# A change to a kernel

A Trainium2 kernel in raw Bass. Each change is traced through the code before it is run; then its result is given, and at the end why.

## The inputs

From the reference program:

~~~python
kernel_name = 'mk_adj_ffn_d1_adj_r2_1f863c'
_drawn_inputs = setup_inputs
def setup_inputs(seed: int=0):
    np.random.seed(seed)
    _w = jnp.asarray
    def _rec_inputs():
        import jax
        import jax.numpy as jnp
        _gk = jax.random.key(seed)
        x = -0.0002928 + 1 * jax.random.normal(jax.random.fold_in(_gk, 1), (32, 256, 256), jnp.float32)
        _a = jax.random.bernoulli(jax.random.fold_in(_gk, 2), 0.0625, (256, 256))
        adj = _a.astype(jnp.int32)
        return (x, adj)
    x, adj = _rec_inputs()
    def _L0_gnn_setup():
        import jax, jax.numpy as jnp
        import numpy as np
        D_MODEL = 256
        NUM_HEADS = 8
        D_HEAD = D_MODEL // NUM_HEADS
        B, N = (4, 1024)
        key = jax.random.key(seed)
        ks = jax.random.split(key, 10)
        s = 1.0 / np.sqrt(D_MODEL)
        inp = {'h': jax.random.normal(ks[0], (B, N, D_MODEL), dtype=jnp.float32), 'adj': jax.random.randint(ks[1], (N, N), 0, 2, dtype=jnp.int32), 'Wq': jax.random.uniform(ks[2], (D_MODEL, D_MODEL), jnp.float32, -s, s), 'bq': jax.random.uniform(ks[3], (D_MODEL,), jnp.float32, -s, s), 'Wk': jax.random.uniform(ks[4], (D_MODEL, D_MODEL), jnp.float32, -s, s), 'bk': jax.random.uniform(ks[5], (D_MODEL,), jnp.float32, -s, s), 'Wv': jax.random.uniform(ks[6], (D_MODEL, D_MODEL), jnp.float32, -s, s), 'bv': jax.random.uniform(ks[7], (D_MODEL,), jnp.float32, -s, s), 'Wo': jax.random.uniform(ks[8], (D_MODEL, D_MODEL), jnp.float32, -s, s), 'bo': jax.random.uniform(ks[9], (D_MODEL,), jnp.float32, -s, s)}
        return inp
    _L0_gnn_all = _L0_gnn_setup()
    _L0_gnn_in = {k: v for k, v in _L0_gnn_all.items() if k in ('Wq', 'bq', 'Wk', 'bk', 'Wv', 'bv', 'Wo', 'bo')}
    del _L0_gnn_all
    def _L0_ffn_setup():
        import jax, jax.numpy as jnp
        import numpy as np
        NEXPERTS = 16
        key = jax.random.key(seed)
        k1, k2, k3, k4 = jax.random.split(key, 4)
        B, S, D = (4, 1024, 256)
        E, Sets, F = (16, 4, 32)
        scale = 0.02
        return {'x': jax.random.normal(k1, (B, S, D), dtype=jnp.float32), 'controller': jax.random.normal(k2, (D, E, Sets), dtype=jnp.float32) * scale, 'f1': jax.random.normal(k3, (D, E, Sets, F), dtype=jnp.float32) * scale, 'f2': jax.random.normal(k4, (E, Sets, F, D), dtype=jnp.float32) * scale}
    _L0_ffn_all = _L0_ffn_setup()
    _L0_ffn_in = {k: v for k, v in _L0_ffn_all.items() if k in ('controller', 'f1', 'f2')}
    del _L0_ffn_all
    return {'x': x, 'adj': adj, 'L0_gnn_Wq': _L0_gnn_in['Wq'], 'L0_gnn_bq': _L0_gnn_in['bq'], 'L0_gnn_Wk': _L0_gnn_in['Wk'], 'L0_gnn_bk': _L0_gnn_in['bk'], 'L0_gnn_Wv': _L0_gnn_in['Wv'], 'L0_gnn_bv': _L0_gnn_in['bv'], 'L0_gnn_Wo': _L0_gnn_in['Wo'], 'L0_gnn_bo': _L0_gnn_in['bo'], 'L0_ffn_controller': _L0_ffn_in['controller'], 'L0_ffn_f1': _L0_ffn_in['f1'], 'L0_ffn_f2': _L0_ffn_in['f2']}
def setup_inputs(seed=0):
    import zlib
    import numpy as np
    out = dict(_drawn_inputs(seed))
    spreads = {}
    factors = {'L0_gnn_bq': 28.886, 'L0_gnn_bk': 64.0, 'L0_gnn_bv': 2.804}
    for name, (base, spread) in spreads.items():
        noise = np.random.default_rng([zlib.crc32(name.encode()), seed]).standard_normal(out[name].shape)
        drawn = base * np.exp(spread * noise) if base else spread * noise
        out[name] = jnp.asarray(drawn.astype(out[name].dtype))
    for name, factor in factors.items():
        out[name] = (out[name] * factor).astype(out[name].dtype)
    return out
~~~

## The kernel

This version passes the check below. Parts that the changes do not touch are left out, as marked.

~~~python
from contextlib import ExitStack
import numpy as np
import concourse.bass as bass
from concourse import mybir
F32 = mybir.dt.float32
F32R = mybir.dt.float32r
BF16 = mybir.dt.bfloat16
I32 = mybir.dt.int32
ALU = mybir.AluOpType
ACT = mybir.ActivationFunctionType
AX = mybir.AxisListType
P = 128
# ... lines 13 to 16 left out
T = 16
def gnn_moe_kernel(nc, x, adj, Wq, bq, Wk, bk, Wv, bv, Wo, bo, controller, f1, f2, out):
    B, N, D = x.shape
    DH = D // HEADS
    KT = D // P
    QT = N // P
# ... lines 23 to 26 left out
    TILES = B * N // P
    ES = controller.shape[1] * controller.shape[2]
    F = f1.shape[3]
    CT = 16
    CHUNKS = TILES // CT
    UT = 4
    UNITS = CT // UT
    GPT = P // T
# ... lines 35 to 41 stand in the diff
    scratch = nc.dram_tensor("scratch", (CHUNKS * CG, ES * D), F32, kind="Internal").ap()
    def by_group(c, q):
        rows = slice(c * CG, c * CG + CG) if isinstance(c, int) else bass.ds(c * CG, CG)
        return scratch[rows, 4 * q * D:4 * (q + 1) * D]
    def by_expert(c, tile):
        first = c * CG + GPT * tile
        rows = slice(first, first + GPT) if isinstance(c, int) else bass.ds(first, GPT)
        return scratch[rows, :].rearrange("(c two) (e d) -> (two e) c d", two=2, d=D)
    xt = x.rearrange("b (t p) d -> p (b t) d", p=P)
    ot = out.rearrange("b (t p) d -> p (b t) d", p=P)
    with ExitStack() as ctx:
        def sb(name, shape, dt=F32):
            return ctx.enter_context(nc.sbuf_tensor(name, shape, dt))
        def sem(name):
            return ctx.enter_context(nc.semaphore(name))
# ... lines 57 to 63 left out
        mv = sb("mv", [P, 2 * QT, 2])
# ... lines 65 to 79 left out
        def place(name, shape, dt=F32):
            v = nc.alloc_sbuf_tensor_at(name, shape, dt, offset=at[0])
            at[0] += int(np.prod(shape[1:])) * (2 if dt == BF16 else 4)
            return v
# ... lines 84 to 102 left out
        XS = place("XS", [P, KT, ES, CG])
        h2 = place("h2", [P, 2, UT, D])
        h2T = place("h2T", [P, KT, UT * P])
        LT = h2T[:, 0, :]
        permT = place("permT", [P, CT * P])
        inner = h2T[:, :, :].rearrange("p k (b g) -> p (k b) g", g=CG)
        stage = place("stage", [P, SLOTS, 4, D])
        XRlast = nc.alloc_sbuf_tensor_at("XRlast", [P, CT, 4, D], F32, offset=floor)
# ... lines 111 to 117 stand in the diff
        S = bank[0:3]
        PTb = bank[4:6]
        Ob = bank[6]
        M = (bank[7], bank[3])
# ... lines 122 to 125 left out
        zeroed = sem("zeroed")
# ... lines 127 to 152 left out
        wo_ready = sem("wo_ready")
        res_done = sem("res_done")
        h2_done = sem("h2_done")
# ... lines 156 to 162 stand in the diff
        in_ready = sem("in_ready")
        in_dve, in_act = sem("in_dve"), sem("in_act")
# ... lines 165 to 171 stand in the diff
        block = ctx.enter_context(nc.Block())
        def in_loop(n):
            return not isinstance(n, int)
        def batches(eng, body):
            body(0, 0, False)
            body(1, 1, False)
            with eng.Fori(1, B // 2 - 1) as i:
                for par in range(2):
                    body(i * 2 + par, par, False)
            body(B - 2, 0, False)
            body(B - 1, 1, True)
        def xbatch(v, b):
            return v[:, b * QT:b * QT + QT, :] if isinstance(b, int) else v[:, bass.ds(b * QT, QT), :]
        def xtile(i):
            return X1[:, i, :] if isinstance(i, int) else X1[:, bass.ds(i, 1), :].rearrange("p o d -> p (o d)")
        def prev(b):
# ... lines 188 to 202 stand in the diff
            return 4 + 2 * ((2 * q + hf) % PAIRS_OF_BANKS) if (2 * q + hf) % PAIRS_OF_BANKS < 2 else 2
        def products(q, hf):
            b = first_bank(q, hf)
            return stage[:, q % SLOTS, 2 * hf:2 * hf + 2, :], banks[:, b:b + 2, 0:D]
# ... lines 207 to 211 left out
        def _(sp):
            for k, W in enumerate((Wq, Wk, Wv, Wo)):
                sp.dma_start(wtmp[:, 2 * k:2 * k + 2, :], W.rearrange("(t p) i -> p t i", p=P)).then_inc(w_in, 16)
            sp.dma_start(adjs, adj.rearrange("(t p) k -> p t k", p=P)).then_inc(w_in, 16)
            def load_x(b, par):
                if in_loop(b) or (b - par) * 8 > 0:
                    sp.wait_ge(x_in[par], (b - par) * 8)
                sp.dma_start(xbatch(X1, b), xbatch(xt, b)).then_inc(x_in[par], 16)
            def stack_parts(b, par):
                sp.wait_ge(q_saved, b + 1)
                sp.wait_ge(k_saved, b + 1)
                for j in range(HPG):
                    src = parts[32 * j:32 * j + 32, :, :, :].rearrange("p s g n -> p s (g n)")
# ... lines 225 to 238 left out
            sp.dma_start(f1s[:, :, :, :], f1.rearrange("(t p) e s f -> p t (e s) f", p=P)).then_inc(ffn_in, 16)
            for half in range(2):
                sp.dma_start(ctl[:, :, half, :], controller.rearrange("(t p) e s -> p t (e s)", p=P)).then_inc(ffn_in, 16)
            sp.dma_start(f2s[:, :, :], f2.rearrange("e s f d -> (e s f) d").rearrange("(q p) d -> p q d", p=P))\
              .then_inc(ffn_in, 16)
            def move(c, q):
                n = c * QUADS + q
                sp.wait_ge(st_dve, n + 1)
                sp.wait_ge(st_act, n + 1)
# ... lines 248 to 260 stand in the diff
                tiles = slice(2 * n, 2 * n + 2) if isinstance(n, int) else bass.ds(n * 2, 2)
                sp.dma_start(ot[:, tiles, :], X1[:, tiles, :]).then_inc(out_done, 16)
# ... lines 263 to 274 stand in the diff
                sp.wait_ge(m, CHUNKS * uses_of_slot(i) * 16)
            for i in range(4):
                rows = slice((CHUNKS - 1) * CG + 4 * GPT * i, (CHUNKS - 1) * CG + 4 * GPT * (i + 1))
                sp.dma_start(XRlast[:, 4 * i:4 * i + 4, :, :].rearrange("p t j d -> p (t j) d"),
# ... lines 279 to 282 left out
            sp.wait_ge(out_done, CHUNKS * (CT // 2) * 16)
        @block.gpsimd
        def _(pool):
            nc.gpsimd.memset(ident[:, :], 0.0).then_inc(consts, 1)
# ... lines 287 to 293 stand in the diff
                nc.gpsimd.memset(tie[:, 0, t:t + 1], float(values[t])).then_inc(zeroed, 1)
            pool.wait_ge(bias_done, 1)
            def add_bo(b, par, last):
# ... lines 297 to 300 left out
            def keep(c, u):
                n = c * UNITS + u
                pool.wait_ge(perm_done, n + 1)
                if in_loop(c) or (c - 1) * (CT // 2) + 2 * u + 2 > 0:
                    pool.wait_ge(sc_ready, (c - 1) * (CT // 2) + 2 * u + 2)
# ... lines 306 to 313 left out
        def _(pe):
# ... lines 315 to 328 left out
            def h_transpose(b):
                pe.wait_ge(ln_done, b + 1)
                if in_loop(b) or b > 0:
                    pe.wait_ge(v_saved, b)
                for t in range(QT):
                    for k in range(KT):
                        last = nc.tensor.transpose(M[0][:, k * N + t * P:k * N + t * P + P],
                                                   hn[:, t, k * P:k * P + P], ident[:, :])
                last.then_inc(hT_ready, 1)
# ... lines 338 to 343 left out
            def q_project(b):
                pe.wait_ge(hT_saved, b + 1)
                if isinstance(b, int) and b < 3:
                    if in_loop(b) or b > 0:
                        pe.wait_ge(q_saved, b)
                else:
                    if in_loop(b) or b - 2 > 0:
                        pe.wait_ge(res_done, b - 2)
                project(0, M[1], q_ready)
            def k_project(b):
                pe.wait_ge(hT_saved, b + 1)
                project(1, M[0], k_ready)
# ... lines 356 to 362 left out
            def scores(b, par, n):
                pr, t = divmod(n, 2)
                if pr < 2 and t == 0:
                    pe.wait_ge(stacked[par][pr], 128 * (b // 2 + 1) if isinstance(b, int) else (b - par) * 64 + 128)
                before = n - 3 if n > 2 else (-2, -1, -3)[n]
                if in_loop(b) or b * 8 + before + 1 > 0:
                    pe.wait_ge(max_done, b * 8 + before + 1)
# ... lines 370 to 375 left out
            def p_transpose(b, h):
                pr = h // 2
                if h % 2 == 0:
                    pe.wait_ge(exp_done, b * 8 + 2 * pr + 2)
                if in_loop(b) or b * 4 + pr > 0:
                    pe.wait_ge((pt_dve, pt_act)[h % 2], b * 4 + pr)
                for k in range(QT):
                    for t in range(QT):
                        last = nc.tensor.transpose(PTb[h % 2][:, k * N + t * P:k * N + t * P + P],
                                                   Ps[:, pr % 2, t, h % 2, k * P:k * P + P], ident[:, :])
                last.then_inc(pt_ready, 1)
            def pv(b, par, g):
# ... lines 388 to 400 left out
            def r_transpose(b, last):
# ... lines 402 to 422 left out
            k_project(0)
            v_project(0)
            h_transpose(1)
            def batch(b, par, last):
# ... lines 427 to 462 stand in the diff
            pv(B - 1, 1, 1)
# ... lines 464 to 470 stand in the diff
                for k in range(KT):
                    for t in range(UT):
                        last = nc.tensor.transpose(bank[k][:, t * P:t * P + P],
                                                   h2[:, par, t, k * P:k * P + P], ident[:, :])
                last.then_inc(h2T_ready, 1)
# ... lines 476 to 513 stand in the diff
                    pe.wait_ge((in_act, in_dve)[q % 2], c * per + before + 1)
                for k in range(KT):
                    for j in range(4):
                        last = nc.tensor.matmul(bank[q % 2][32 * j:32 * j + 32, 0:CG],
                                                f1s[:, k, 4 * q + j, :], XS[:, k, 4 * q + j, :],
                                                start=(k == 0), stop=(k == KT - 1))
                last.then_inc(in_ready, 1)
            def contract(c, q):
# ... lines 522 to 533 stand in the diff
                    for j in (2 * hf, 2 * hf + 1):
                        r = slice(32 * j, 32 * j + 32)
                        last = nc.tensor.matmul(bank[first_bank(q, hf) + j % 2][:, 0:D], inner[r, q % INNERS, :],
                                                f2s[r, q, :], start=True, stop=True)
                    last.then_inc(f2_ready, 1)
            def scatter_last(s):
                if s % 2 == 0:
                    pe.wait_ge(last_in[s // 2], 16)
                if s == 0:
                    pe.wait_ge(kept, CHUNKS * UNITS)
                if s > 3:
                    pe.wait_ge(fin_done, (CHUNKS - 1) * (CT // 2) + s - 3)
                for tt in range(2):
                    for j in range(4):
                        pr = (2 * s + tt) * 4 + j
# ... lines 549 to 551 left out
                last.then_inc(sc_ready, 1)
            def scatter(c, s):
                n = c * (CT // 2) + s
                if s == 0:
                    pe.wait_ge(kept, (c + 1) * UNITS)
# ... lines 557 to 588 stand in the diff
                        expand(c, q + 1)
                    contract(c, q)
            unit_transpose(0, 0)
# ... lines 592 to 606 left out
        def _(act):
            for t, b in ((bqs, bq), (bks, bk), (bvs, bv)):
                act.dma_start(t[:, :], b.rearrange("(g p) -> p g", p=P), allow_slow_non_contiguous=True).then_inc(w_in, 16)
            act.dma_start(bob[:, :, :], bo.partition_broadcast(P).unsqueeze(1).broadcast_to([P, 2, D])).then_inc(w_in, 16)
            act.wait_ge(w_in, 16 * 9)
            nc.scalar.mul(bqs[:, :], bqs[:, :], -SCALE).then_inc(act_chain, 1)
            for k in range(4):
                act.wait_ge(wt_ready, k + 1)
                nc.scalar.mul(WT[:, k, :, :], bank[k][:, :], -SCALE if k == 0 else 1.0).then_inc(wt_saved, 1)
            act.wait_ge(act_chain, 1)
            def save_hT(b):
                act.wait_ge(hT_ready, b + 1)
                nc.scalar.copy(hT[:, :, :], M[0][:, :]).then_inc(hT_saved, 1)
            def apply_norm(b, par):
                c = QT * par
                act.wait_ge(root_done, b + 1)
                if in_loop(b) or b > 0:
                    act.wait_ge(hT_ready, b)
                for t in range(QT):
                    last = nc.scalar.activation(hn[:, t, :], xtile(b * QT + t), ACT.Identity,
                                                bias=shift[:, c + t:c + t + 1], scale=root[:, 1, c + t:c + t + 1])
                last.then_inc(ln_done, 1)
            def save_v(b, par):
                act.wait_ge(v_ready, b + 1)
# ... lines 631 to 637 stand in the diff
                for g in range(G):
                    last = nc.scalar.activation(parts[:, 2 * which, g, :], M[1 - which][:, g * N:g * N + N], ACT.Identity,
                                                bias=bias[:, g:g + 1])
# ... lines 641 to 645 left out
            def save_k(b, par):
                save_high(b, par, 1, k_ready, bks, k_high)
            def exps(b, n):
                pr, t = divmod(n, 2)
                if n == 0:
                    if in_loop(b) or b > 0:
                        act.wait_ge(rexp_done, b)
                act.wait_ge(max_done, b * 8 + n + 1)
                for h in range(2):
                    last = nc.scalar.activation(Ps[:, pr % 2, t, h, :], Ps[:, pr % 2, t, h, :],
                                                ACT.Exp, bias=nmax[:, pr % 2, t, h:h + 1], scale=-1.0,
                                                accum_out=sums[:, 2 * pr + h, t:t + 1])
                last.then_inc(exp_done, 1)
            def save_pt(b, h):
                act.wait_ge(pt_ready, b * 8 + h + 1)
                if in_loop(b) or 2 * b + h // 4 - 1 > 0:
                    act.wait_ge(pv_ready, 2 * b + h // 4 - 1)
                nc.scalar.copy(PTs[:, h, :], PTb[h % 2][:, :]).then_inc(pt_act, 1)
            def save_rbc(b):
                act.wait_ge(rbc_ready, b + 1)
                nc.scalar.copy(rbc[:, :, :], M[1][:, :]).then_inc(rbc_saved, 1)
# ... lines 667 to 669 left out
            save_k(0, 0)
            save_v(0, 0)
            apply_norm(1, 1)
            save_hT(1)
# ... lines 674 to 704 stand in the diff
            def save_h2T(n):
                act.wait_ge(h2T_ready, n + 1)
                if in_loop(n) or n > 0:
                    act.wait_ge(perm_done, n)
# ... lines 709 to 736 stand in the diff
                    if q >= INNERS:
                        act.wait_ge(f2_ready, (c * QUADS + q - INNERS) * 2 + 2)
                    nc.scalar.activation(inner[:, q % INNERS, :], bank[q % 2][:, 0:CG], ACT.Relu).then_inc(in_act, 1)
                save_inner(0)
                for q in range(QUADS):
                    if q + 1 < QUADS and (q + 1) % 2 == 0:
                        save_inner(q + 1)
                    act.wait_ge(f2_ready, (c * QUADS + q) * 2 + 2)
                    s = q % SLOTS
# ... lines 746 to 755 stand in the diff
            with act.Fori(1, CHUNKS - 1) as c:
                for u in range(UNITS):
# ... lines 758 to 763 left out
        def _(dve):
# ... lines 765 to 775 left out
            nc.vector.tensor_copy(bvx, bvs[:, :].unsqueeze(2).broadcast_to([P, KT, P])).then_inc(setup_dve, 1)
            dve.wait_ge(bias_ready, 1)
            nc.vector.tensor_tensor(bob[:, :, :], bob[:, :, :],
                                    bank[4][:, 0:D].unsqueeze(1).broadcast_to([P, 2, D]), ALU.add).then_inc(bias_done, 1)
# ... lines 780 to 796 left out
            ROOT_STEPS = 11
# ... lines 798 to 800 left out
            def sums_of(b):
                for half in range(2):
                    dve.wait_ge(x_in[half], (b // 2) * 16 + 16 if isinstance(b, int) else b * 8 + 16)
                mark(nc.vector.memset(newt[:, :], 0.0))
                for t in range(2 * QT):
                    last = nc.vector.bn_stats(stats[:, t, :], xtile(b * QT + t))
                mark(last)
            def mean_variance(dst, tiles):
                chain_wait()
                nc.vector.memset(newt[:, :], 0.0)
                for t in range(tiles):
                    last = nc.vector.bn_aggr(dst[:, t, :], stats[:, t, :])
                mark(last)
            def step(i, b):
                chain_wait()
                if i == 1:
                    if in_loop(b) or b > 0:
                        dve.wait_ge(ln_done, b)
                if i < ROOT_STEPS:
                    mark(root_step(i, 2 * QT, mv[:, :, 1]))
                else:
                    nc.vector.scalar_tensor_tensor(shift[:, :], mv[:, :, 0], -1.0, root[:, 1, 0:2 * QT], ALU.mult, ALU.mult)\
                        .then_inc(root_done, 2)
            def save_low(b, which, g):
                if g == 0:
                    dve.wait_ge((q_high, k_high)[which], b + 1)
                low = nc.vector.scalar_tensor_tensor(parts[:, 2 * which + 1, g, :], M[1 - which][:, g * N:g * N + N],
                                                     (bqs, bks)[which][:, g:g + 1],
                                                     parts[:, 2 * which, g, :].bitcast(F32), ALU.add, ALU.subtract)
                if g == G - 1:
                    low.then_inc((q_saved, k_saved)[which], 1)
            def maximum(b, n, between=None):
                pr, t = divmod(n, 2)
                if t == 0:
                    if in_loop(b) or b * 8 + (2 * pr - 2) > 0:
                        dve.wait_ge(pt_ready, b * 8 + (2 * pr - 2))
# ... lines 837 to 845 left out
            def save_pt(b, h):
                dve.wait_ge(pt_ready, b * 8 + h + 1)
                if in_loop(b) or 2 * b + h // 4 - 1 > 0:
                    dve.wait_ge(pv_ready, 2 * b + h // 4 - 1)
                nc.vector.tensor_copy(PTs[:, h, :], PTb[h % 2][:, :]).then_inc(pt_dve, 1)
# ... lines 851 to 881 left out
            mean_variance(mv, 2 * QT)
            for i in range(ROOT_STEPS + 1):
                step(i, 0)
            for which in range(2):
                for g in range(G):
                    save_low(0, which, g)
            before = chain[1]
            FRONT = 3 + ROOT_STEPS
            BACK = 3
            PAIR = FRONT + 2 * BACK
            assert PAIR % 2 == 0
            def batch(b, par, last):
                first = isinstance(b, int) and b == 0
                late = isinstance(b, int) and b >= B - 2
                def norm_step(i):
                    if not late and par == 0:
                        step(i, b + 2)
                chain[0], chain[1] = (before if first else
                                      (b - par) * (PAIR // 2) + (before - BACK + 1 + par * (FRONT + BACK))), 0
# ... lines 901 to 939 stand in the diff
                save_pt(b, 4)
                if not first:
                    sums_of_result(prev(b))
                    mean_variance(mvr, QT)
                    keep_statistics(prev(b))
                reciprocals(b)
            batches(dve, batch)
            chain[0], chain[1] = chain[0] + chain[1], 0
            save_pt(B - 1, 6)
            normalise(B - 1)
# ... lines 950 to 952 left out
            keep_statistics(B - 1)
            mark(nc.vector.memset(rsum[:, :, :], 0.0))
            chain_wait()
# ... lines 956 to 963 stand in the diff
                        mean, r = mv2[:, tile, 0:1], root[:, 1, tile:tile + 1]
                    else:
                        mean = mv2[:, bass.ds(tile, 1), 0:1].rearrange("p a b -> p (a b)")
# ... lines 967 to 978 stand in the diff
                    r = slice(64 * half, 64 * half + 64)
                    def own(v):
                        return v.rearrange("p (c two t) -> p c two t", two=2, t=T)[:, :, half, :]
                    top = gmax[r, :].rearrange("p (c two) -> p c two", two=2)[:, :, half:half + 1]
# ... lines 983 to 1005 stand in the diff
                n = c * UNITS + u + 1
                chain[0], chain[1] = (n - 1) * 2 + base + 2, 0
# ... lines 1008 to 1026 stand in the diff
                    if q >= INNERS:
                        dve.wait_ge(f2_ready, (c * QUADS + q - INNERS) * 2 + 2)
                    nc.vector.tensor_scalar(inner[:, q % INNERS, :], bank[q % 2][:, 0:CG], 0.0, None, ALU.max)\
                        .then_inc(in_dve, 1)
                for q in range(QUADS):
                    if q + 1 < QUADS and (q + 1) % 2 == 1:
                        save_inner(q + 1)
                    dve.wait_ge(f2_ready, (c * QUADS + q) * 2 + 1)
                    s = q % SLOTS
# ... lines 1036 to 1047 stand in the diff
            with dve.Fori(1, CHUNKS - 1) as c:
                for u in range(UNITS):
                    unit(c, u, True, True)
# ... lines 1051 to 1073 left out
~~~

## The check

Each version is built for the chip and then run in the instruction-level simulator with its race detector on. The run must end, and the outputs must be finite and agree with the reference within bounds. A version can fail by a data race, a semaphore race, a deadlock, NaN or inf, wrong values, a read of memory that it has not written, or a refusal by the build. The simulator fills memory that was never written with NaN and refuses most reads of bytes that still belong to an earlier tile.

## Change 1, to the kernel above

~~~diff
--- before.py
+++ after.py
@@ -35,7 +35,7 @@
     CG = CT * GPT
     CP = CG // 2
     QUADS = ES // 4
-    SLOTS = 3
+    SLOTS = 4
     INNERS = 8
     PAIRS_OF_BANKS = 3
     assert D == 2 * P and N == 2 * P and DH == 32 and ES == 64 and F == 32 and CG == P and B % 4 == 0
@@ -111,7 +111,7 @@
         XR = stage
         assert at[0] >= attention_end
         one = place("one", [P, 2, UT * P])
-        permBD = place("permBD", [P, 2, 2, 4, P])
+        permR = place("permR", [P, 2, UT * P])
         assert at[0] <= nc.sbuf_usable_end
         banks = ctx.enter_context(nc.psum_tensor("bank", [P, 8, 512], F32))
         bank = [banks[:, i, :] for i in range(8)]
@@ -156,7 +156,7 @@
         h2T_ready, h2T_saved = sem("h2T_ready"), sem("h2T_saved")
         log_ready, perm_done = sem("log_ready"), sem("perm_done")
         pbt_ready = sem("pbt_ready")
-        pbd_dve, pbd_act = sem("pbd_dve"), sem("pbd_act")
+        perm_saved = sem("perm_saved")
         sel_ready = sem("sel_ready")
         sel_dve, sel_act = sem("sel_dve"), sem("sel_act")
         kept = sem("kept")
@@ -165,7 +165,7 @@
         f2_ready = sem("f2_ready")
         st_dve, st_act = sem("st_dve"), sem("st_act")
         moved = [sem(f"moved{i}") for i in range(SLOTS)]
-        gathered = [sem("gathered0"), sem("gathered1")]
+        gathered = [sem(f"gathered{i}") for i in range(SLOTS)]
         sc_ready = sem("sc_ready")
         fin_done = sem("fin_done")
         out_done = sem("out_done")
@@ -188,15 +188,10 @@
             return b - 1
         def s_bank(n):
             return S[n % 3]
-        def copy_selected(copy, u, m):
-            t, k = divmod(m, 2)
-            tile = u * UT + t
-            src = bank[4 + (8 * u + m) % 3][:, :].rearrange("p (g e) -> p g e", e=ES)
-            return copy(XS[:, k, :, GPT * tile:GPT * tile + GPT].rearrange("p e g -> p g e"), src)
-        def one_hot_block(half, j):
-            r = slice(32 * j, 32 * j + 32)
-            return (permBD[r, half, :, j, :],
-                    bank[3][r, half * 2 * P:(half + 1) * 2 * P].rearrange("p (t e) -> p t e", t=2))
+        def copy_selected(copy, tile, hf):
+            first = GPT * tile + 4 * hf
+            return copy(XS[:, :, :, first:first + 4].rearrange("p k e (j two) -> p k e j two", two=2),
+                        banks[:, 4 + 2 * hf:6 + 2 * hf, 0:2 * P].rearrange("p j (k two e) -> p k e j two", k=KT, two=2))
         def out_bank(s):
             return bank[(7, 0, 1, 2)[s % 4]]
         def first_bank(q, hf):
@@ -248,13 +243,12 @@
                 sp.dma_start(by_group(c, q), stage[:, q % SLOTS, :, :].rearrange("p j d -> p (j d)"))\
                     .then_inc(moved[q % SLOTS], 16)
             def gather(c, tile):
-                if tile < 2:
+                if tile == 0:
                     for i, m in enumerate(moved):
                         sp.wait_ge(m, (c + 1) * uses_of_slot(i) * 16)
-                else:
-                    if in_loop(c) or c * (CT // 2) + tile // 2 > 0:
-                        sp.wait_ge(sc_ready, c * (CT // 2) + tile // 2)
-                sp.dma_start(XR[:, tile % 2, :, :], by_expert(c, tile)).then_inc(gathered[tile % 2], 16)
+                elif tile >= SLOTS:
+                    sp.wait_ge(sc_ready, c * (CT // 2) + tile // 2 - 1)
+                sp.dma_start(XR[:, tile % SLOTS, :, :], by_expert(c, tile)).then_inc(gathered[tile % SLOTS], 16)
             def store(c, s):
                 n = c * (CT // 2) + s
                 sp.wait_ge(fin_done, n + 1)
@@ -263,12 +257,13 @@
             with sp.Fori(0, CHUNKS - 1) as c:
                 for q in range(QUADS):
                     move(c, q)
+                gather(c, 0)
+                gather(c, 1)
                 for s in range(CT // 2):
-                    gather(c, 2 * s)
-                    gather(c, 2 * s + 1)
-                    if s > 0:
-                        store(c, s - 1)
-                store(c, CT // 2 - 1)
+                    if s + 1 < CT // 2:
+                        gather(c, 2 * s + 2)
+                        gather(c, 2 * s + 3)
+                    store(c, s)
             for q in range(QUADS):
                 move(CHUNKS - 1, q)
             for i, m in enumerate(moved):
@@ -287,7 +282,6 @@
             pool.wait_ge(consts, 1)
             nc.gpsimd.affine_select(out=ident[:, :], in_=ident[:, :], compare_op=ALU.not_equal, fill=1.0, base=0,
                                     pattern=[[-1, P]], channel_multiplier=1).then_inc(consts, 1)
-            nc.gpsimd.memset(permBD[:, :, :, :, :], 0.0).then_inc(zeroed, 1)
             nc.gpsimd.memset(one[:, :, :], 0.0).then_inc(zeroed, 1)
             values = np.linspace(0.0, 1e-6, T).astype(np.float32)
             for t in range(T):
@@ -427,36 +421,36 @@
                 first = isinstance(b, int) and b == 0
                 late = isinstance(b, int) and b >= B - 2
                 scores(b, par, 0)
-                if not last:
-                    q_project(b + 1)
                 scores(b, par, 1)
                 if not first:
                     p_transpose(prev(b), 6)
                     p_transpose(prev(b), 7)
+                if not last:
+                    k_project(b + 1)
+                    q_project(b + 1)
                 scores(b, par, 2)
                 scores(b, par, 3)
-                if not last:
-                    k_project(b + 1)
-                scores(b, par, 4)
-                scores(b, par, 5)
-                p_transpose(b, 0)
-                p_transpose(b, 1)
                 if not first:
                     pv(prev(b), 1 - par, 1)
+                scores(b, par, 4)
+                p_transpose(b, 0)
+                if not first:
                     r_transpose(prev(b), last)
+                p_transpose(b, 1)
                 if not last:
                     v_project(b + 1)
+                scores(b, par, 5)
+                scores(b, par, 6)
                 p_transpose(b, 2)
-                scores(b, par, 6)
+                scores(b, par, 7)
                 p_transpose(b, 3)
                 if not first:
                     o_project(prev(b))
                 p_transpose(b, 4)
-                scores(b, par, 7)
-                pv(b, par, 0)
+                p_transpose(b, 5)
                 if not late:
                     h_transpose(b + 2)
-                p_transpose(b, 5)
+                pv(b, par, 0)
             batches(pe, batch)
             p_transpose(B - 1, 6)
             p_transpose(B - 1, 7)
@@ -464,7 +458,7 @@
             r_transpose(B - 1, True)
             o_project(B - 1)
             pe.wait_ge(ffn_in, 16 * 4)
-            pe.wait_ge(zeroed, 2 + T)
+            pe.wait_ge(zeroed, 1 + T)
             pe.wait_ge(res_done, B)
             def unit_transpose(n, par):
                 pe.wait_ge(h2_done, n + 1)
@@ -476,38 +470,33 @@
             def logits(n):
                 pe.wait_ge(h2T_saved, n + 1)
                 if in_loop(n) or n > 0:
-                    pe.wait_ge(perm_done, n)
+                    pe.wait_ge(perm_saved, n)
                 for k in range(KT):
                     last = nc.tensor.matmul(bank[2][:, :], ctl[:, k, :, :], h2T[:, k, :],
                                             start=(k == 0), stop=(k == KT - 1))
                 last.then_inc(log_ready, 1)
             def one_hot_transpose(n, par):
                 pe.wait_ge(perm_done, n + 1)
-                if in_loop(n) or 2 * n > 0:
-                    pe.wait_ge(pbd_dve, 2 * n)
-                if in_loop(n) or 2 * n > 0:
-                    pe.wait_ge(pbd_act, 2 * n)
                 for t in range(UT):
-                    last = nc.tensor.transpose(bank[3][:, t * P:t * P + P],
+                    last = nc.tensor.transpose(bank[2][:, t * P:t * P + P],
                                                one[:, par, t * P:t * P + P], ident[:, :])
                 last.then_inc(pbt_ready, 1)
             def select(c, u, t):
-                n = c * UNITS + u
-                half = t // 2
-                pe.wait_ge(pbd_dve, 2 * n + half + 1)
-                pe.wait_ge(pbd_act, 2 * n + half + 1)
+                tile = u * UT + t
+                if t == 0:
+                    pe.wait_ge(perm_saved, c * UNITS + u + 1)
+                if tile > 0:
+                    pe.wait_ge(sel_dve, c * CT + tile)
+                    pe.wait_ge(sel_act, c * CT + tile)
+                elif in_loop(c) or c > 0:
+                    pe.wait_ge(st_dve, c * QUADS)
+                    pe.wait_ge(st_act, c * QUADS)
                 for k in range(KT):
-                    m = 8 * u + 2 * t + k
-                    if m >= 3:
-                        o = m - 3
-                        pe.wait_ge(sel_act if o % 2 else sel_dve, c * 4 * UNITS + o // 2 + 1)
-                    elif m == 0:
-                        if in_loop(c) or c * QUADS > 0:
-                            pe.wait_ge(st_dve, c * QUADS)
-                        if in_loop(c) or c * QUADS > 0:
-                            pe.wait_ge(st_act, c * QUADS)
-                    nc.tensor.matmul(bank[4 + m % 3][:, :], h2[:, u % 2, t, k * P:k * P + P],
-                                     permBD[:, half, t % 2, :, :], start=True, stop=True).then_inc(sel_ready, 1)
+                    for j in range(4):
+                        r = slice(32 * j, 32 * j + 32)
+                        last = nc.tensor.matmul(bank[4 + j][:, k * P:k * P + P], h2[r, u % 2, t, k * P:k * P + P],
+                                                permR[r, u % 2, t * P:t * P + P], start=True, stop=True)
+                last.then_inc(sel_ready, 1)
             def expand(c, q):
                 if q > 1:
                     per, before = relu_half(q - 2)
@@ -522,12 +511,11 @@
                 n = c * QUADS + q
                 per, before = relu_half(q)
                 pe.wait_ge((in_act, in_dve)[q % 2], c * per + before + 1)
-                if q == 0:
+                if q == 1:
                     if in_loop(c) or c > 0:
                         pe.wait_ge(fin_done, c * (CT // 2))
-                if q == 1 and not (isinstance(c, int) and c == CHUNKS - 1):
-                    pe.wait_ge(pbd_dve, 2 * (c + 1) * UNITS + 2)
-                    pe.wait_ge(pbd_act, 2 * (c + 1) * UNITS + 2)
+                    if in_loop(c) or c < CHUNKS - 1:
+                        pe.wait_ge(perm_saved, (c + 1) * UNITS + 1)
                 for hf in range(2):
                     if 2 * q + hf >= PAIRS_OF_BANKS:
                         pe.wait_ge((st_act, st_dve)[hf], n - 1 + hf)
@@ -557,32 +545,35 @@
                 if s > 0:
                     pe.wait_ge(fin_done, n)
                 for tt in range(2):
-                    pe.wait_ge(gathered[tt], (n + 1) * 16)
+                    tile = 2 * s + tt
+                    pe.wait_ge(gathered[tile % SLOTS], (c * (CT // SLOTS) + tile // SLOTS + 1) * 16)
                     for j in range(4):
                         pr = (2 * s + tt) * 4 + j
-                        last = nc.tensor.matmul(bank[7][32 * j:32 * j + 32, tt * D:tt * D + D],
-                                                permT[:, pr * 32:pr * 32 + 32], XR[:, tt, j, :],
+                        last = nc.tensor.matmul(bank[3][32 * j:32 * j + 32, tt * D:tt * D + D],
+                                                permT[:, pr * 32:pr * 32 + 32], XR[:, tile % SLOTS, j, :],
                                                 start=True, stop=True)
                 last.then_inc(sc_ready, 1)
             def unit(c, u, front, back):
                 n = c * UNITS + u + 1
+                if back and u > 0:
+                    scatter(c - 1, 2 * u)
                 select(c, u, 0)
                 if front:
                     unit_transpose(n, (u + 1) % 2)
                 select(c, u, 1)
                 if front:
                     logits(n)
+                if back and u == 0:
+                    scatter(c - 1, 0)
+                select(c, u, 2)
                 if back:
-                    scatter(c - 1, 2 * u)
-                select(c, u, 2)
+                    scatter(c - 1, 2 * u + 1)
+                select(c, u, 3)
                 if front:
                     one_hot_transpose(n, (u + 1) % 2)
-                select(c, u, 3)
-                if back:
-                    scatter(c - 1, 2 * u + 1)
             def experts(c):
-                pe.wait_ge(sel_dve, (c + 1) * UNITS * 4)
-                pe.wait_ge(sel_act, (c + 1) * UNITS * 4)
+                pe.wait_ge(sel_dve, (c + 1) * CT)
+                pe.wait_ge(sel_act, (c + 1) * CT)
                 expand(c, 0)
                 for q in range(QUADS):
                     if q + 1 < QUADS:
@@ -631,7 +622,7 @@
                 nc.scalar.copy(Vs[:, par, :, :], M[0][:, :].rearrange("p (t d) -> p t d", t=QT)).then_inc(v_saved, 1)
             def save_high(b, par, which, ready, bias, done):
                 act.wait_ge(ready, b + 1)
-                if which == 0:
+                if which == 1 or isinstance(b, int) and b == 0:
                     for h in range(2):
                         if in_loop(b) or stacked_before(b, par) > 0:
                             act.wait_ge(stacked[1 - par][h], stacked_before(b, par))
@@ -674,31 +665,31 @@
             def batch(b, par, last):
                 first = isinstance(b, int) and b == 0
                 late = isinstance(b, int) and b >= B - 2
+                if not first:
+                    save_pt(prev(b), 7)
                 exps(b, 0)
                 if not last:
+                    save_k(b + 1, 1 - par)
+                exps(b, 1)
+                if not last:
                     save_q(b + 1, 1 - par)
-                exps(b, 1)
-                if not first:
-                    save_pt(prev(b), 7)
-                if not last:
-                    save_k(b + 1, 1 - par)
-                exps(b, 2)
-                save_pt(b, 1)
+                if not late:
+                    apply_norm(b + 2, par)
                 if not first:
                     save_rbc(prev(b))
+                exps(b, 2)
                 exps(b, 3)
+                save_pt(b, 1)
                 exps(b, 4)
                 exps(b, 5)
                 save_pt(b, 3)
                 if not last:
                     save_v(b + 1, 1 - par)
-                if not late:
-                    apply_norm(b + 2, par)
                 exps(b, 6)
+                exps(b, 7)
+                save_pt(b, 5)
                 if not late:
                     save_hT(b + 2)
-                exps(b, 7)
-                save_pt(b, 5)
             batches(act, batch)
             save_pt(B - 1, 7)
             save_rbc(B - 1)
@@ -709,28 +700,22 @@
                 for k in range(KT):
                     last = nc.scalar.copy(h2T[:, k, :], bank[k][:, :])
                 last.then_inc(h2T_saved, 1)
-            def save_one_hot(n, half):
+            def save_one_hot(n, par):
                 act.wait_ge(pbt_ready, n + 1)
-                if in_loop(n) or n * 8 - 4 + 4 * half > 0:
-                    act.wait_ge(sel_ready, n * 8 - 4 + 4 * half)
-                for j in (0, 1):
-                    last = nc.scalar.copy(*one_hot_block(half, j))
-                last.then_inc(pbd_act, 1)
-            def save_selected(c, u, m):
-                act.wait_ge(sel_ready, (c * UNITS + u) * 8 + m + 1)
-                copy_selected(nc.scalar.copy, u, m).then_inc(sel_act, 1)
+                nc.scalar.copy(permR[:, par, :], bank[2][:, :]).then_inc(perm_saved, 1)
+            def save_selected(c, u, t):
+                act.wait_ge(sel_ready, c * CT + u * UT + t + 1)
+                copy_selected(nc.scalar.copy, u * UT + t, 1).then_inc(sel_act, 1)
             def unit(c, u, front):
                 n = c * UNITS + u + 1
-                save_selected(c, u, 1)
+                save_selected(c, u, 0)
                 if front:
                     save_h2T(n)
+                save_selected(c, u, 1)
+                save_selected(c, u, 2)
                 save_selected(c, u, 3)
-                save_selected(c, u, 5)
                 if front:
-                    save_one_hot(n, 0)
-                save_selected(c, u, 7)
-                if front:
-                    save_one_hot(n, 1)
+                    save_one_hot(n, (u + 1) % 2)
             def experts(c):
                 def save_inner(q):
                     act.wait_ge(in_ready, c * QUADS + q + 1)
@@ -746,10 +731,9 @@
                     if in_loop(c) or c * uses_of_slot(s) + q // SLOTS > 0:
                         act.wait_ge(moved[s], (c * uses_of_slot(s) + q // SLOTS) * 16)
                     nc.scalar.copy(*products(q, 1)).then_inc(st_act, 1)
-            act.wait_ge(zeroed, 2 + T)
+            act.wait_ge(zeroed, 1 + T)
             save_h2T(0)
             save_one_hot(0, 0)
-            save_one_hot(0, 1)
             for u in range(UNITS):
                 unit(0, u, True)
             experts(0)
@@ -901,39 +885,38 @@
                 if last:
                     chain[0] -= FRONT
                 maximum(b, 0)
-                maximum(b, 1)
                 if not first:
                     save_pt(prev(b), 6)
+                maximum(b, 1)
                 if not late and par == 0:
                     sums_of(b + 2)
-                maximum(b, 2)
-                if not late and par == 0:
                     mean_variance(mv, 2 * QT)
                 if not last:
-                    save_low(b + 1, 0, 0)
+                    save_low(b + 1, 1, 0)
                 norm_step(0)
                 if not last:
+                    save_low(b + 1, 1, 1)
+                norm_step(1)
+                if not last:
+                    save_low(b + 1, 0, 0)
+                norm_step(2)
+                if not last:
                     save_low(b + 1, 0, 1)
-                norm_step(1)
-                maximum(b, 3, lambda: norm_step(2))
                 norm_step(3)
-                if not last:
-                    save_low(b + 1, 1, 0)
-                norm_step(4)
-                if not last:
-                    save_low(b + 1, 1, 1)
+                maximum(b, 2, lambda: norm_step(4))
                 norm_step(5)
-                maximum(b, 4, lambda: norm_step(6))
+                maximum(b, 3, lambda: norm_step(6))
                 norm_step(7)
+                maximum(b, 4, lambda: norm_step(8))
+                norm_step(9)
                 save_pt(b, 0)
-                norm_step(8)
-                maximum(b, 5, lambda: norm_step(9))
                 norm_step(10)
                 if not first:
                     normalise(prev(b))
                 norm_step(11)
+                maximum(b, 5)
+                maximum(b, 6)
                 save_pt(b, 2)
-                maximum(b, 6)
                 maximum(b, 7)
                 if not first:
                     residual(prev(b))
@@ -956,8 +939,8 @@
             inverse_root(TILES, mv2[:, :, 1])
             base = chain[0] + chain[1]
             def norm_unit(n, par):
-                if in_loop(n) or n * 8 - 8 > 0:
-                    dve.wait_ge(sel_ready, n * 8 - 8)
+                if in_loop(n) or n * UT - UT > 0:
+                    dve.wait_ge(sel_ready, n * UT - UT)
                 for t in range(UT):
                     tile = n * UT + t
                     if isinstance(n, int):
@@ -967,12 +950,13 @@
                         r = root[:, 1, bass.ds(tile, 1)]
                     last = nc.vector.tensor_scalar(h2[:, par, t, :], xtile(tile), mean, r, ALU.subtract, ALU.mult)
                 last.then_inc(h2_done, 1)
-            def one_hot(n, par):
+            def tied_logits(n):
                 dve.wait_ge(log_ready, n + 1)
                 link(nc.vector.tensor_tensor(LT.rearrange("p (g t) -> p g t", t=T),
                                              bank[2][:, :].rearrange("p (g t) -> p g t", t=T),
                                              tie[:, :, :].broadcast_to([P, UT * GPT, T]), ALU.add))
                 link(nc.vector.tensor_reduce(gmax[:, :], LT.rearrange("p (g t) -> p g t", t=T), AX.X, ALU.max))
+            def one_hot(n, par):
                 if in_loop(n) or n - 1 > 0:
                     dve.wait_ge(kept, n - 1)
                 for half in range(2):
@@ -983,23 +967,16 @@
                     last = nc.vector.tensor_tensor(own(one[r, par, :]), own(LT[r, :]),
                                                    top.broadcast_to([64, UT * 4, T]), ALU.is_equal)
                 last.then_inc(perm_done, 1)
-            def save_one_hot(n, half):
-                dve.wait_ge(pbt_ready, n + 1)
-                if in_loop(n) or n * 8 - 4 + 4 * half > 0:
-                    dve.wait_ge(sel_ready, n * 8 - 4 + 4 * half)
-                for j in (2, 3):
-                    last = nc.vector.tensor_copy(*one_hot_block(half, j))
-                last.then_inc(pbd_dve, 1)
-            def save_selected(c, u, m):
-                dve.wait_ge(sel_ready, (c * UNITS + u) * 8 + m + 1)
-                copy_selected(nc.vector.tensor_copy, u, m).then_inc(sel_dve, 1)
+            def save_selected(c, u, t):
+                dve.wait_ge(sel_ready, c * CT + u * UT + t + 1)
+                copy_selected(nc.vector.tensor_copy, u * UT + t, 0).then_inc(sel_dve, 1)
             def in_last(c):
                 return isinstance(c, int) and c == CHUNKS - 1
             def finish(c, s):
                 n = c * (CT // 2) + s
                 dve.wait_ge(sc_ready, n + 1)
                 xb = X1[:, 2 * n:2 * n + 2, :] if isinstance(n, int) else X1[:, bass.ds(n * 2, 2), :]
-                product = out_bank(s) if in_last(c) else bank[7]
+                product = out_bank(s) if in_last(c) else bank[3]
                 nc.vector.tensor_tensor(xb, xb, product[:, :].rearrange("p (t d) -> p t d", t=2), ALU.add)\
                     .then_inc(fin_done, 1)
             def unit(c, u, front, back):
@@ -1008,19 +985,17 @@
                 if front:
                     norm_unit(n, (u + 1) % 2)
                 save_selected(c, u, 0)
+                save_selected(c, u, 1)
+                if back:
+                    finish(c - 1, 2 * u)
+                if front:
+                    tied_logits(n)
                 save_selected(c, u, 2)
                 if front:
                     one_hot(n, (u + 1) % 2)
-                save_selected(c, u, 4)
-                if back:
-                    finish(c - 1, 2 * u)
-                if front:
-                    save_one_hot(n, 0)
-                save_selected(c, u, 6)
                 if back:
                     finish(c - 1, 2 * u + 1)
-                if front:
-                    save_one_hot(n, 1)
+                save_selected(c, u, 3)
             def experts(c):
                 def save_inner(q):
                     dve.wait_ge(in_ready, c * QUADS + q + 1)
@@ -1036,12 +1011,11 @@
                     if in_loop(c) or c * uses_of_slot(s) + q // SLOTS > 0:
                         dve.wait_ge(moved[s], (c * uses_of_slot(s) + q // SLOTS) * 16)
                     nc.vector.tensor_copy(*products(q, 0)).then_inc(st_dve, 1)
-            dve.wait_ge(zeroed, 2 + T)
+            dve.wait_ge(zeroed, 1 + T)
             chain[0], chain[1] = base, 0
             norm_unit(0, 0)
+            tied_logits(0)
             one_hot(0, 0)
-            save_one_hot(0, 0)
-            save_one_hot(0, 1)
             for u in range(UNITS):
                 unit(0, u, True, False)
             experts(0)
~~~

### Trace

1. Hunks in order.
- `SLOTS` 3→4: `stage`, `moved`, slot arithmetic.
- `permBD` becomes `permR`.
- `pbd_dve`/`pbd_act` become `perm_saved`.
- `gathered` has one semaphore per slot.
- `copy_selected` reads banks 4 to 7 and writes `XS`.
- `gather` prefetches into four slots, and the SP loop is reordered.
- The `permBD` memset goes, so the `zeroed` target is `1 + T`.
- PE attention batch reordered.
- `one_hot_transpose` uses bank 2; `select` issues 32-row matmuls to banks 4 to 7; `scatter` moves from bank 7 to bank 3.
- ACT: `save_high` parity condition, batch order, one-hot and selection saves.
- DVE: batch order, `tied_logits` split off, saves per tile, `finish` on bank 3.

2. Sizes. `stage` grows from 3·4·256·4 = 12288 to 16384 bytes. `permBD` was 2·2·4·128·4 = 8192 bytes and `permR` is 2·512·4 = 4096. The net is 0. `XRlast` is 16·4·256·4 = 65536 bytes, the same as `XS` (2·64·128·4), so it ends where `XS` ends.

3. Zeroed count. One memset of `one` plus T = 16 tie memsets gives 17 = `1 + T`. PE, ACT and DVE all wait for that, which agrees.

4. Selection values. `permR[r, ...]` with r = 32j holds groups 2j and 2j+1, and `one` is nonzero only on its own half, so `bank[4 + j]` column (two, e) is group 2j+two. The copy for hf takes j = 2hf, 2hf+1 into group columns 4hf to 4hf+3. The placement is right. The four row tiles write four different banks, so the row-tile collision does not arise. Is the operand legal? The source has steps k 128, e 1, j 512, two 64: four free dims beside the partition. The Trainium skill's SBUF page describes an operand as a start address plus step/count pairs in a 4-D layout, with partitions counted apart. Four free pairs fit that, but whether ACTIVATE takes four is not stated; this stays a residual risk.

5. Select waits. Tile > 0 waits `sel_dve` and `sel_act` ≥ c·16 + tile, so the previous tile's four banks are drained. Tile 0 of c > 0 waits `st_*` ≥ 16c, the end of the former expert phase. Bank 3 as scatter output: `contract` at q = 1 waits `fin_done` ≥ 8c before it reaches bank 2/3. Pair (q=0) uses banks 4 and 6, and q=1, hf=0 is the pair at 2; the moved condition matches the bank move.

6. Gathers. Slot tile % 4 is used 4 times a chunk: `(c*4 + tile//4 + 1)*16`. Tile 4 waits `sc_ready` ≥ 8c+1, so scatter 0 has read tiles 0 and 1; tile 6 waits 8c+2, for tiles 2 and 3. The slots are free in time.

7. Attention, `parts`. K is now saved before Q, and `save_high` waits on `stacked` for which == 1. Q's high follows on the same ACT queue, and each low part waits on its high semaphore. That covers it.

8. PE bank 3 (`M[1]`). `q_project(b+1)` in batch b waits `res_done` ≥ b−1, hence residual(b−2), the last user before it. `q_project(2)` in batch 1 waits `q_saved` ≥ 2. Both hold. Bank 7: `k_project` waits `hT_saved`; `h_transpose(b+2)` waits `v_saved` ≥ b+2, and `save_v(b+1)` stands before `save_hT(b+2)` on ACT.

9. ACT batch order. New text: `save_pt(prev,7)`, `exps 0`, `save_k`, `exps 1`, `save_q`, `apply_norm(b + 2, par)`, `save_rbc(prev(b))`, `exps 2`. The norm moved from after `save_v` to ahead of `save_rbc`. What does it need? `act.wait_ge(root_done, b + 1)` with argument b+2, that is `root_done` ≥ b+3. The only printed increment is `.then_inc(root_done, 2)` at step i = 11.

10. Numbers. Prologue `step(11, 0)`: 2. Batch 0 (par 0): `norm_step(11)` runs `step(11, 2)`: 4. Batch 1, par 1: none. Batch 2: `step(11, 4)`: 6. ACT's waits: `apply_norm(2)` in batch 0 needs 3, so it needs that batch's own step 11. `apply_norm(3)` in batch 1 needs 4, already there. `apply_norm(4)` in batch 2 needs 5, so it must wait for DVE's step 11 of batch 2.

11. Batch 0, does it stall? DVE reaches step 11 past `maximum(0,2)`, `(0,3)`, `(0,4)` and `save_pt(0,0)`. `maximum(0,4)` waits `pt_ready` ≥ 2, i.e. `p_transpose(0,0)` and `(0,1)`, which need `exp_done` ≥ 2. ACT has issued exps 0 and 1 before the norm. `normalise` is skipped by `if not first`. Batch 0 gets through.

12. Batch 2 on DVE: `maximum(2,4)`, `norm_step(9)`, `save_pt(2,0)`, `norm_step(10)`, then `normalise(prev(b))` = `normalise(1)`, only then `norm_step(11)`. `normalise`'s body is in left-out lines. The evidence for what it consumes: `save_rbc` copies the broadcast from bank 3 into SBUF `rbc` and raises `rbc_saved`. At the tail ACT issues `save_rbc(B - 1)` and DVE `normalise(B - 1)`, and no other printed consumer of `rbc` exists. Normalising with the broadcast reciprocals needs `rbc_saved` ≥ 2 for batch 1.

13. Closing the ring. `rbc_saved` ≥ 2 comes from ACT's `save_rbc(1)` in batch 2. ACT is strict FIFO, so it stands behind `apply_norm(4)`. That holds for `root_done` ≥ 5, which DVE raises only after `normalise(1)`. ACT waits on DVE and DVE on ACT. Could PE break it? `r_transpose(1)` can run, but it only raises `rbc_ready`, and the copy is stuck on ACT. In the old ACT order `save_rbc` came after `save_k` and `exps 2`, well ahead of `apply_norm`, so the ring was absent.

14. Would another reader of `rbc` avoid this? If only `residual` read it, `norm_step(11)` would be reached. But `o_project(prev)` comes between `normalise` and `residual` and mixes heads, so per-head reciprocals must be applied before it. That leaves `normalise`.

15. Weighing. The ring is met in the first par-0 batch with a predecessor, b = 2, on every schedule. The expert-phase changes trace clean in the printed lines; the four-dim ACT source is the only competing concern, at build. Forecast: the run is expected to stop with ACT at `root_done` ≥ 5 and DVE at `rbc_saved`.

Verdict before the run: it deadlocks (chance of passing: 10 in 100).

### Result

The version deadlocked.

~~~text
DeadlockException: Deadlock detected!
simulate(): machine quiescent with 5 timeline(s) still parked — deadlock:
  Core 0: ACT waits for DVE, DVE waits for ACT.
  The program has branches, so an instruction said to be still to come may never run.
  Core 0: ACT is stuck at I-3717 (EventSemaphore, just before kernel.py:617): root_done (Sem115) is 4 and must be >= 5. DVE I-4868 (TensorScalarPtr, kernel.py:806) would add 2, but comes 4 instructions after I-4862, where DVE is stuck.
  Core 0: DVE is stuck at I-4862 (RegisterAlu, just before kernel.py:846): rbc_saved (Sem143) is 1 and must be >= 2. ACT I-3737 (TensorCopy, kernel.py:657) would add 1, but comes 5 instructions after I-3717, where ACT is stuck; 4 more instructions would add to it.
  Core 0: PL is stuck at I-6386 (FusedRegOps, just before kernel.py:293): ln_done (Sem111) is 4 and must be >= 5. ACT I-3735 (Activation, kernel.py:617) would add 1, but comes 4 instructions after I-3717, where ACT is stuck; 1 more instruction would add to it.
  Core 0: PE is stuck at I-1226 (RegisterAlu, just before kernel.py:378): exp_done (Sem136) is 18 and must be >= 20. ACT I-3696 (Activation, kernel.py:646) adds 1 on each pass of its loop, and ACT is stuck in that loop at I-3717; 31 more instructions would add to it.
  Core 0: SP is stuck at I-164 (EventSemaphore, just before kernel.py:221): q_saved (Sem123) is 4 and must be >= 5. DVE I-4800 (TensorScalarPtr, kernel.py:811) adds 1 on each pass of its loop, and DVE is stuck in that loop at I-4862; 2 more instructions would add to it.
~~~

## Trying a fix

Steps 9 to 13 found this ring: ACT holds at `root_done` 4 of 5 in `apply_norm`, DVE at `rbc_saved` 1 of 2. The repair must let `save_rbc(prev(b))` issue before that norm; swapping the two calls keeps the norm early.

~~~diff
--- before.py
+++ after.py
@@ -674,8 +674,8 @@
                 if not last:
                     save_q(b + 1, 1 - par)
+                if not first:
+                    save_rbc(prev(b))
                 if not late:
                     apply_norm(b + 2, par)
-                if not first:
-                    save_rbc(prev(b))
                 exps(b, 2)
                 exps(b, 3)
~~~

`save_rbc` now needs PE to reach `r_transpose(prev(b))`, behind `p_transpose(b, 0)`, whose `exp_done` wait is met by exps 0 and 1. DVE can then pass the normalisation and raise `root_done`. No count or space changes. The risks are a wait in the left-out body of `r_transpose` that needs a later ACT step, and an expert-phase fault not yet reached; the printed waits there trace clean. Chance of passing: 84 in 100.

The patched version passed the check.

The run confirms that `save_rbc(prev(b))` can issue ahead of the norm: the patched version ended with right values and no race in the simulator, though it was not run on a chip. It cures the fault. The norm waits for one more step of ACT, and the rest of the change stays. The forecast named as a risk a wait in the left-out body of `r_transpose` that needs a later ACT step, and the run shows that none stopped it. The swap is not the only repair, as "must" would have it: on DVE, `norm_step(11)` ahead of `normalise(prev(b))` would also break this ring (not run).

## Why change 1 failed

The rule is in-order issue: ACT and DVE queues are strict FIFO, as the Trainium skill's page on the TensorEngine states, so a cycle through two queues and two semaphores never clears. The original DVE order also had `normalise` before `norm_step(11)`, but its ACT ran `save_rbc` before `apply_norm`, which protected it. A chip would hang too (not run).

The trace in hindsight. The forecast of a deadlock was right, and steps 9 to 13 decided it.

Step 1 calls the changed test in `save_high` a parity condition, which is wrong: it tests `which`, and whether `b` is 0.

Step 12 inferred the wait inside `normalise` from left-out lines, and step 14 supported it by the position of `o_project`; the message confirms the `rbc_saved` wait. Step 2's claim that `XRlast` ends where `XS` ends rested on `floor`, also left out.

Step 4's doubt about the four-dim ACT source was settled for the build by the failing version, which stopped before that copy ran. The patched version keeps that copy, and the selection, gather and bank 3 changes, and passed the check with them.

To carry over. When an instruction is moved ahead of another on an in-order engine, list what the moved one waits for, then follow the producer engine's queue back to that increment and check whether any wait before it is met, directly or through other engines, only by something now queued behind the moved instruction.
